# A change to a kernel

A Trainium2 kernel in Tile. Each change is traced through the code before it is run; then its result is given, and at the end why.

## The reference

~~~python
import numpy as np
import jax
import jax.numpy as jnp
def _softmax(x, axis=-1):
    return jax.nn.softmax(x, axis=axis)
def _gelu(x):
    return jax.nn.gelu(x, approximate=True)
def _silu(x):
    return jax.nn.silu(x)
def _sigmoid(x):
    return jax.nn.sigmoid(x)
def _layernorm(x, axis=-1, eps=1e-05):
    m = jnp.mean(x, axis=axis, keepdims=True)
    v = jnp.var(x, axis=axis, keepdims=True)
    return (x - m) / jnp.sqrt(v + eps)
def _scatter_add(tgt, idx, src, axis=0):
    return tgt.at[idx].add(src)
def _segment_sum(src, seg, n):
    return jax.ops.segment_sum(src, seg, n)
kernel_name = 'mk_adaln_ffn_d1_seqx_r4_50c2d7'
def setup_inputs(seed: int=0):
    np.random.seed(seed)
    _w = jnp.asarray
    def _rec_inputs():
        import jax
        import jax.numpy as jnp
        _rk = jax.random.key(seed)
        x = -1.394e-06 + 0.9999 * jax.random.normal(jax.random.fold_in(_rk, 1), (16, 256, 512), jnp.float32)
        _lenS = 256 - jax.random.randint(jax.random.fold_in(_rk, 7), (16,), 0, max(1, 256 // 4) + 1, jnp.int32)
        _lenS2 = 256 - jax.random.randint(jax.random.fold_in(_rk, 8), (16,), 0, max(1, 256 // 4) + 1, jnp.int32)
        cond_2048 = -0.00499425 + 1.0058 * jax.random.normal(jax.random.fold_in(_rk, 11), (16, 512), jnp.float32)
        return (x, cond_2048)
    x, cond_2048 = _rec_inputs()
    def _L0_cond_setup():
        import jax, jax.numpy as jnp
        import numpy as np
        B, T, D = (16, 128, 512)
        key = jax.random.key(seed)
        k0, k1, k2, k3 = jax.random.split(key, 4)
        scale = 1.0 / np.sqrt(D)
        return {'initial_state': jax.random.normal(k0, (B, D), jnp.float32), 'inputs': jax.random.normal(k1, (B, T, D), jnp.float32), 'W_ih': jax.random.normal(k2, (D, 3 * D), jnp.float32) * scale, 'W_hh': jax.random.normal(k3, (D, 3 * D), jnp.float32) * scale, 'b_ih': jnp.zeros((3 * D,), jnp.float32), 'b_hh': jnp.zeros((3 * D,), jnp.float32)}
    _L0_cond_all = _L0_cond_setup()
    _L0_cond_in = {k: v for k, v in _L0_cond_all.items() if k in ('W_ih', 'W_hh', 'b_ih', 'b_hh')}
    del _L0_cond_all
    def _L0_ffn_setup():
        import jax, jax.numpy as jnp
        import numpy as np
        NUM_EXPERTS = 16
        C = 1.0
        key = jax.random.key(seed)
        k1, k2, k3 = jax.random.split(key, 3)
        b, s, h = (4, 512, 512)
        return {'x': jax.random.normal(k1, (b, s, h), dtype=jnp.float32), 'router_w': jax.random.normal(k2, (h, NUM_EXPERTS), dtype=jnp.float32) * 0.02, 'router_b': jnp.zeros((NUM_EXPERTS,), dtype=jnp.float32), 'expert_w': jax.random.normal(k3, (h, h), dtype=jnp.float32) * 0.02, 'expert_b': jnp.zeros((h,), dtype=jnp.float32)}
    _L0_ffn_all = _L0_ffn_setup()
    _L0_ffn_in = {k: v for k, v in _L0_ffn_all.items() if k in ('router_w', 'router_b', 'expert_w', 'expert_b')}
    del _L0_ffn_all
    return {'x': x, 'cond_2048': cond_2048, 'L0_cond_W_ih': _L0_cond_in['W_ih'], 'L0_cond_W_hh': _L0_cond_in['W_hh'], 'L0_cond_b_ih': _L0_cond_in['b_ih'], 'L0_cond_b_hh': _L0_cond_in['b_hh'], 'L0_ffn_router_w': _L0_ffn_in['router_w'], 'L0_ffn_router_b': _L0_ffn_in['router_b'], 'L0_ffn_expert_w': _L0_ffn_in['expert_w'], 'L0_ffn_expert_b': _L0_ffn_in['expert_b']}
def reference(x, cond_2048, L0_cond_W_ih, L0_cond_W_hh, L0_cond_b_ih, L0_cond_b_hh, L0_ffn_router_w, L0_ffn_router_b, L0_ffn_expert_w, L0_ffn_expert_b):
    import jax
    import jax.numpy as jnp
    def _L0_cond_ref(initial_state, inputs, W_ih, W_hh, b_ih, b_hh):
        import jax, jax.numpy as jnp
        import numpy as np
        B, T, D = (16, 128, 512)
        def cell(h, x):
            gi = x @ W_ih + b_ih
            gh = h @ W_hh + b_hh
            i_r, i_z, i_n = jnp.split(gi, 3, axis=-1)
            h_r, h_z, h_n = jnp.split(gh, 3, axis=-1)
            r = jax.nn.sigmoid(i_r + h_r)
            z = jax.nn.sigmoid(i_z + h_z)
            n = jnp.tanh(i_n + r * h_n)
            h_new = (1.0 - z) * n + z * h
            return (h_new, h_new)
        xs = jnp.swapaxes(inputs, 0, 1)
        _, hs = jax.lax.scan(cell, initial_state, xs)
        return jnp.swapaxes(hs, 0, 1)
    def _L0_ffn_ref(x, router_w, router_b, expert_w, expert_b):
        import jax, jax.numpy as jnp
        import numpy as np
        NUM_EXPERTS = 16
        C = 1.0
        b, s, h = x.shape
        bs = b * s
        k = min(int(bs * C / NUM_EXPERTS), bs)
        xf = x.reshape(bs, h)
        logits = xf @ router_w + router_b
        S = jax.nn.softmax(logits, axis=-1)
        G, idx = jax.lax.top_k(S.T, k)
        tokens = xf[idx]
        out = jnp.einsum('ekh,hd->ekd', tokens, expert_w) + expert_b
        weighted = G[..., None] * out
        y = jnp.zeros((bs, h), dtype=x.dtype).at[idx.reshape(-1)].add(weighted.reshape(-1, h))
        return y.reshape(b, s, h)
    x = x + _L0_ffn_ref(_L0_cond_ref(cond_2048, x, L0_cond_W_ih, L0_cond_W_hh, L0_cond_b_ih, L0_cond_b_hh), L0_ffn_router_w, L0_ffn_router_b, L0_ffn_expert_w, L0_ffn_expert_b)
    return x
_drawn_inputs = setup_inputs
def setup_inputs(seed=0):
    import zlib
    import numpy as np
    out = dict(_drawn_inputs(seed))
    spreads = {'L0_cond_b_ih': (0.0, 0.8),
     'L0_cond_b_hh': (0.0, 0.8),
     'L0_ffn_router_b': (0.0, 0.8),
     'L0_ffn_expert_b': (0.0, 0.718)}
    factors = {'cond_2048': 8.0, 'L0_cond_W_hh': 4.561, 'L0_ffn_router_w': 3.627}
    for name, (base, spread) in spreads.items():
        noise = np.random.default_rng([zlib.crc32(name.encode()), seed]).standard_normal(out[name].shape)
        drawn = base * np.exp(spread * noise) if base else spread * noise
        out[name] = jnp.asarray(drawn.astype(out[name].dtype))
    for name, factor in factors.items():
        out[name] = (out[name] * factor).astype(out[name].dtype)
    return out
~~~

## The kernel

This version passes the check below. Parts that the changes do not touch are left out, as marked.

~~~python
from contextlib import ExitStack
import concourse.bass as bass
import concourse.tile as tile
from concourse import mybir
from concourse.masks import make_identity
from concourse._compat import with_exitstack
F32 = mybir.dt.float32
BF16 = mybir.dt.bfloat16
F16 = mybir.dt.float16
I32 = mybir.dt.int32
AF = mybir.ActivationFunctionType
ALU = mybir.AluOpType
AX = mybir.AxisListType
@with_exitstack
def kernel_body(
    ctx: ExitStack,
    tc: tile.TileContext,
    x: bass.AP,
    cond: bass.AP,
    w_ih: bass.AP,
    w_hh: bass.AP,
    b_ih: bass.AP,
# ... lines 23 to 28 left out
):
    nc = tc.nc
    B, T, D = x.shape
    E = router_w.shape[1]
    P = 128
    QD = 32
    KC = D // P
    TG = P // B
    NG = T // TG
    TOPK = min(B * T // E, B * T)
    const = ctx.enter_context(tc.tile_pool(name="const", bufs=1))
    xs = const.tile([P, NG, D], F32, name="xs")
    ht = const.tile([P, NG, KC, P], F32, name="ht")
    HD = D // 2
    ewr = const.tile([P, KC, E + D], F32, name="ewr")
    lg = const.tile([P, E, NG], F32, name="lg")
    eb = const.tile([P, D], F32, name="eb")
    tot = const.tile([P, NG], F32, name="tot")
    QG = NG * E // P
    GH = P // E
    ident = const.tile([P, P], F32, name="ident")
    same_f = const.tile([P, P], F32, name="same_f")
    same_h = const.tile([P, P], F16, name="same_h")
    row_of = const.tile([P, GH], F32, name="row_of")
    ones_b = const.tile([P, B], F32, name="ones_b")
    zero = const.tile([P, QD], BF16, name="zero")
    nc.gpsimd.memset(zero, 0.0)
    def make_masks():
        make_identity(nc, ident)
        nc.gpsimd.memset(ones_b, 1.0)
        shift = GH.bit_length() - 1
        at = xs[:, NG - 7, 0:3].bitcast(I32)
        nc.gpsimd.iota(at[:, 0:1], pattern=[[0, 1]], base=0, channel_multiplier=1)
        nc.vector.tensor_single_scalar(at[:, 1:2], at[:, 0:1], shift, ALU.logical_shift_right)
        nc.vector.tensor_single_scalar(at[:, 2:3], at[:, 0:1], GH - 1, ALU.bitwise_and)
        at_f = xs[:, NG - 8, 0:3]
        nc.vector.tensor_copy(at_f, at)
        to_i = xs[:, NG - 9, 0 : 2 * P].bitcast(I32).rearrange("p (o e h) -> p o e h", o=2, h=GH)
        nc.gpsimd.iota(to_i[:, 0, :, :], pattern=[[1, E], [0, GH]], base=0, channel_multiplier=0)
        nc.gpsimd.iota(to_i[:, 1, :, :], pattern=[[0, E], [1, GH]], base=0, channel_multiplier=0)
        to = xs[:, NG - 10, 0 : 2 * P].rearrange("p (o n) -> p o n", o=2)
        nc.vector.tensor_copy(to, to_i.rearrange("p o e h -> p o (e h)"))
        nc.vector.tensor_scalar(same_f, to[:, 0, :], at_f[:, 1:2], None, ALU.is_equal)
        nc.vector.tensor_copy(same_h, same_f)
        nc.vector.tensor_scalar(row_of, to[:, 1, 0:GH], at_f[:, 2:3], None, ALU.is_equal)
    def begin_sums(bank):
        n = bank.shape[-1]
        for j in range(KC):
            nc.tensor.matmul(
                bank[QD * j : QD * (j + 1)],
                zero,
                zero[:, 0:E].unsqueeze(1).to_broadcast([P, n // E, E]),
                start=True,
                stop=True,
                tile_position=(0, QD * j),
            )
    early_groups = [0, 1, 2] + [g for g in range(KC, NG - KC) if g % KC < 2]
    late_groups = [g for g in range(NG) if g not in early_groups]
    def wide(g):
        return ht[:, g, :, :].rearrange("p k d -> p (k d)")
    ps_m = ctx.enter_context(tc.tile_pool(name="ps_m", bufs=2, space=bass.MemoryType.PSUM))
    def late_part(g, pe, k, cols):
        for j in range(KC):
            q = slice(QD * j, QD * (j + 1))
            nc.tensor.matmul(
                pe[q, cols],
                ht[:, g, k, q],
                ewr[:, k, E:][:, cols],
                start=False,
                stop=(k == KC - 1),
                tile_position=(0, QD * j),
                skip_group_check=True,
            )
# ... lines 102 to 108 left out
    def late_begin(pool):
        g, cols = late_items[len(late_done) + len(late)]
        pe = pool.tile([P, D], F32, name="pe", tag="pe")
        nc.scalar.copy(pe[:, cols], eb[:, cols])
        late.append(pe)
    def late_parts():
        for i, (g, cols) in enumerate(late_items):
# ... lines 116 to 130 left out
    parts = late_parts()
    def expert_for(n):
        for _ in range(n):
            next(parts, None)
    with (
        tc.tile_pool(name="wts", bufs=1) as wts,
        tc.tile_pool(name="xa", bufs=1) as xap,
        tc.tile_pool(name="xT", bufs=2) as xtp,
        tc.tile_pool(name="gates", bufs=1) as gp,
        tc.tile_pool(name="states", bufs=1) as sp,
        tc.tile_pool(name="ps_g", bufs=1, space=bass.MemoryType.PSUM) as ps_g,
    ):
        hs = sp.tile([P, KC, 2 * TG + 1, B], F32, name="hs")
        def slot(s):
            return 1 + (s - 1) % (2 * TG) if s else 0
        wih = wts.tile([P, KC, 3, D], F32, name="wih")
        whh = wts.tile([P, KC, 3, D], F32, name="whh")
        bias = wts.tile([P, 3, P], F32, name="bias")
        nb = wts.tile([P, P], F32, name="nb")
        rb = wts.tile([P, E], F32, name="rb")
        b_raw = xs[0:2, NG - 4 : NG - 1, :]
        b_n = xs[0:1, NG - 1, :]
        c0 = xs[:, NG - 5, 0:P]
        ones = wts.tile([2, QD], F32, name="ones")
        nc.vector.memset(ones, 1.0)
        banks = [ps_g.tile([P, D], F32, name=f"gates{i}") for i in range(6)]
        ra = [bank[:, 0 : 2 * P].rearrange("p (g d) -> p g d", d=P) for bank in banks[0:2]]
        hn = [bank[:, 0 : 2 * P] for bank in banks[2:4]]
        zz = [bank[:, 0:P] for bank in banks[4:6]]
        def quadrant(j, m=QD):
            return slice(QD * j, QD * j + m)
        def columns(ap, j):
            return ap.rearrange("p (c j i) -> p j c i", j=KC, i=QD)[:, j]
        def load_rows(dst, src, form):
            rows = src.rearrange(form, c=KC)
            for h in range(2):
                ks = slice(KC // 2 * h, KC // 2 * (h + 1))
                queues[h].dma_start(out=dst[:, ks, :], in_=rows[:, ks, :])
        xT = {}
        def load_xa(g, xa, j, qs):
            for o in range(2):
                q = QD * j + B * o
                qs[o].dma_start(
                    out=xa[q : q + B],
                    in_=x[:, g * TG + o : (g + 1) * TG : 2, j * P : (j + 1) * P],
                )
        def load_x(g, j, s):
            cols = slice(j * P, (j + 1) * P)
            nc.gpsimd.tensor_copy(xs[0:1, g, cols][:, 0:1], hs[0:1, 0, slot(s), 0:1])
            nc.sync.dma_start(out=xs[:, g, cols], in_=x[:, g * TG : (g + 1) * TG, cols])
        def new_xa():
            return xap.tile([P, TG // 2, P], F32, name="xa")
        def turn_x(g, xa, pairs=slice(0, TG // 2)):
            if g not in xT:
                xT[g] = xtp.tile([P, TG // 2, P], F32, name="xt")
            nc.vector.transpose(
                xT[g][:, pairs, :].rearrange("p q (c r) -> p q c r", c=KC),
                xa[:, pairs, :].rearrange("p q (i c) -> p q c i", c=KC),
            )
        queues = (nc.sync, nc.scalar)
        ET = mybir.EngineType
        xa0 = new_xa()
        xa1 = new_xa()
        with tc.manual_schedule(engines={ET.SP, ET.Activation, ET.Pool}):
            def load_pairs(p, n, queue):
                for j in range(KC):
                    for i in range(n):
                        at = 2 * (p + i)
                        queue.dma_start(
                            out=xa0[quadrant(j), p + i, :],
                            in_=x[:, at : at + 2, j * P : (j + 1) * P].rearrange("b o d -> o b d"),
                        )
            for i, gate in enumerate((0, 2, 1)):
                load_rows(wih[:, :, i, :], w_ih[:, gate * D : (gate + 1) * D], "(p c) n -> p c n")
            for gate in (0, 2, 1):
                load_rows(whh[:, :, gate, :], w_hh[:, gate * D : (gate + 1) * D], "(c p) n -> p c n")
# ... lines 207 to 212 left out
            load_pairs(0, 2, nc.gpsimd)
# ... lines 214 to 218 left out
            load_pairs(2, TG // 2 - 2, nc.sync)
            for j in range(KC):
                load_xa(1, xa1, j, (nc.sync, nc.sync))
# ... lines 222 to 225 left out
        def biases(i):
            for dst, rows in (
                (ra[i][:, 0, :], b_raw[:, 0, :]),
                (ra[i][:, 1, :], b_raw[0:1, 2, :]),
                (hn[i][:, 0:P], b_n),
                (zz[i], b_raw[:, 1, :]),
            ):
                for j in range(KC):
                    nc.tensor.matmul(
                        dst[quadrant(j)],
                        ones[0 : rows.shape[0]],
                        columns(rows, j),
                        start=False,
                        stop=True,
                        tile_position=(0, QD * j),
                        skip_group_check=True,
                    )
        turned = gp.tile([P, P], F32, name="nT")
        def of_step(ap, odd):
            return ap.rearrange("p (c q b) -> p c q b", q=2, b=B)[:, :, odd, :]
        def gather(g):
            n = TG - 1 if g == NG - 1 else TG
            at = slot(g * TG + 1)
            for k in range(KC):
                nc.gpsimd.tensor_copy(
                    ht[:, g, k, :].rearrange("p (b t) -> p b t", t=TG)[:, :, 0:n],
                    hs[:, k, at : at + n, :].rearrange("p t b -> p b t"),
                )
        def logits(pl, ks, groups=range(KC), t=slice(0, TG)):
            by_t = lambda ap: ap.rearrange("p (b t) -> p b t", t=TG)[:, :, t]
            for k in ks:
                for g in groups:
                    q = quadrant(g % KC, E)
                    n = slice(0, P) if t == slice(0, TG) else None
                    nc.tensor.matmul(
                        pl[q, n] if n else by_t(pl[q]),
                        ewr[:, k, 0:E],
                        ht[:, g, k, n] if n else by_t(ht[:, g, k, :]),
                        start=False,
                        stop=(k == KC - 1),
                        tile_position=(0, QD * (g % KC)),
                        skip_group_check=True,
                    )
        def last_logits(pl):
            j = KC - 1
            for k in range(KC):
                nc.tensor.matmul(
                    pl[quadrant(j, E)].rearrange("p (b t) -> p b t", t=TG)[:, :, TG - 1],
                    ewr[:, k, 0:E],
                    hs[:, k, slot(T), :],
                    start=False,
                    stop=(k == KC - 1),
                    tile_position=(0, QD * j),
                    skip_group_check=True,
                )
                if k == KC // 2 - 1:
                    expert_for(1)
        def less_max(h, pl):
            l = gp.tile([P, KC, QD], F32, name="l")
            nc.vector.transpose(l.rearrange("p c e -> p (c e)"), pl)
            nc.vector.tensor_tensor(
                l[:, :, 0:E], l[:, :, 0:E], rb.unsqueeze(1).to_broadcast([P, KC, E]), ALU.add
            )
            mx = gp.tile([P, KC], F32, name="mx")
            nc.vector.tensor_reduce(mx, l[:, :, 0:E], AX.X, ALU.max)
            nc.vector.tensor_tensor(
                lg[:, :, KC * h : KC * (h + 1)],
                l[:, :, 0:E].rearrange("p c e -> p e c"),
                mx.unsqueeze(1).to_broadcast([P, E, KC]),
                ALU.subtract,
            )
        def softmax(gs, stage):
            w = lg[:, :, gs]
            if stage == 0:
                nc.scalar.activation(w, w, AF.Exp)
            elif stage == 1:
                nc.vector.tensor_reduce(tot[:, gs], w.rearrange("p e g -> p g e"), AX.X, ALU.add)
            elif stage == 2:
                nc.vector.reciprocal(tot[:, gs], tot[:, gs])
            else:
                n = gs.stop - gs.start
                nc.vector.tensor_tensor(w, w, tot[:, gs].unsqueeze(1).to_broadcast([P, E, n]), ALU.mult)
        pes = {}
        def expert_begin(g):
            pes[g] = ps_m.tile([P, D], F32, name="pe", tag="pe")
            nc.scalar.copy(pes[g], eb)
        def expert(g, unit):
            quarter, k = divmod(unit, KC)
            at = P * quarter
            for j in range(KC):
                nc.tensor.matmul(
                    pes[g][quadrant(j), at : at + P],
                    ht[:, g, k, quadrant(j)],
                    ewr[:, k, E + P * quarter : E + P * (quarter + 1)],
                    start=False,
                    stop=(k == KC - 1),
                    tile_position=(0, QD * j),
                    skip_group_check=True,
                )
        def expert_done(g, half):
            d = slice(HD * half, HD * (half + 1))
            to = xs[:, NG - 4, :] if g == 0 else wide(g)
            nc.vector.tensor_copy(to[:, d], pes[g][:, d])
        def preset_first(p):
            nc.scalar.copy(ra[p % 2], bias[:, 0:2, :])
        def preset_rest(p):
            nc.scalar.copy(hn[p % 2][:, 0:P], nb)
            if p % (KC * TG // 2) == TG + 1:
                nc.scalar.copy(
                    hn[p % 2][:, P:].rearrange("p (c e) -> p c e", e=QD),
                    zero.unsqueeze(1).to_broadcast([P, KC, QD]),
                )
            nc.scalar.copy(zz[p % 2], bias[:, 2, :])
        def x_part(p, k, z):
            g, pair = divmod(p, TG // 2)
            lhs = xT[g][:, pair, QD * k : QD * (k + 1)]
            for j in range(KC):
                q = quadrant(j)
                dst, rhs = (
                    (zz[p % 2][q], columns(wih[:, k, 2, :], j))
                    if z
                    else (ra[p % 2][q], columns(wih[:, k, 0:2, :].rearrange("p g d -> p (g d)"), j))
                )
                nc.tensor.matmul(
                    dst, lhs, rhs, start=False, stop=(k == KC - 1), tile_position=(0, QD * j), skip_group_check=True
                )
        def h_part(s, gate, ks):
            p, odd = divmod(s, 2)
            m = QD if odd else B
            dst, gate_ = {"r": (ra[p % 2][:, 0, :], 0), "z": (zz[p % 2], 1), "n": (hn[p % 2][:, 0:P], 2)}[gate]
            for k in ks:
                lhs = hs[:, k, slot(s) - odd : slot(s) + 1, :].rearrange("p t b -> p (t b)")
                for j in range(KC):
                    nc.tensor.matmul(
                        dst[quadrant(j, m)],
                        lhs,
                        columns(whh[:, k, gate_, :], j),
                        start=False,
                        stop=(k == KC - 1),
                        tile_position=(0, QD * j),
                        skip_group_check=True,
                    )
        idles = [ps_m.tile([P, D], F32, name="idle", tag="pe") for _ in range(2)]
        def keep_clock(n):
            for i in range(n):
                begin_sums(idles[i % 2])
        with tc.manual_schedule(engines={ET.PE, ET.DVE}):
            for bank in banks:
                begin_sums(bank)
            keep_clock(22)
            biases(1)
            biases(0)
            nc.vector.tensor_copy(bias[:, 0:2, :], ra[1])
            nc.vector.tensor_copy(nb, hn[1][:, 0:P])
            nc.vector.tensor_copy(bias[:, 2, :], zz[1])
            keep_clock(12)
            for pair in range(2):
                turn_x(0, xa0, slice(pair, pair + 1))
            for z in (False, True):
                for pair in range(2):
                    for k in range(KC):
                        x_part(pair, k, z)
            keep_clock(2)
            nc.vector.transpose(turned, c0)
            nc.vector.tensor_copy(hs[:, :, 0, :], of_step(turned, 0))
        make_masks()
        xa_next = xa1
        first, second = range(KC // 2), range(KC // 2, KC)
        with tc.manual_schedule(engines={ET.PE, ET.Activation, ET.DVE, ET.Pool, ET.SP}):
            seen = gp.tile([1, 8], F32, name="seen")
# ... lines 396 to 398 left out
            for s in range(T):
# ... lines 400 to 405 left out
                r = gp.tile([P, P], F32, name=f"r{odd}")
                nc.scalar.activation(r, ra[p % 2][:, 0, :], AF.Sigmoid)
                if not odd and 0 < p < T // 2 - 1:
# ... lines 409 to 412 left out
                if 2 <= s < T - 2:
                    for k in range(3, KC) if odd else range(3):
                        x_part(p + 1, k, False)
                    if odd:
                        for k in range(KC):
                            x_part(p + 1, k, True)
                apart = g and g % KC == 0 and c < 2
                taken = done.pop(0) if done else None
                if apart:
                    logits(hn[(p + 1) % 2][:, P:], (2 * c, 2 * c + 1), range(g - KC, g))
                else:
                    while units and n_units - len(units) < s - TG + 1:
# ... lines 425 to 429 left out
                if s == T - 2:
                    logits(hn[0][:, P:], range(KC), range(NG - KC, NG - 1))
                if s == T - 1:
                    logits(hn[0][:, P:], range(KC), range(NG - 1, NG), slice(0, TG - 1))
                if s >= T - 2:
                    expert_for(2)
# ... lines 436 to 439 left out
                t, nT, zT = (
                    [gp.tile([P, P // 2], F32, name=f"{name}{half}") for half in range(2)]
                    for name in (f"t{odd}", "nT", "zT")
                )
                u, v = (
                    [gp.tile([P, KC // 2, B], F32, name=f"{name}{half}") for half in range(2)]
                    for name in ("u", "v")
                )
                zs = gp.tile([P, P], F32, name=f"zs{odd}")
                for half, cols, ks in halves:
                    nc.vector.tensor_tensor(t[half], r[:, cols], hn[p % 2][:, cols], ALU.mult)
                for half, cols, ks in halves:
                    nc.vector.tensor_tensor(t[half], t[half], ra[p % 2][:, 1, cols], ALU.add)
# ... lines 453 to 455 left out
                if not odd and 0 < p < T // 2 - 1:
                    preset_rest(p + 1)
                def turn_n(half):
                    nc.vector.transpose(nT[half], t[half])
                def turn_z(half):
                    nc.vector.transpose(zT[half], zs[:, halves[half][1]])
                def less_n(half):
                    nc.vector.tensor_tensor(
                        u[half], hs[:, halves[half][2], slot(s), :], of_step(nT[half], odd), ALU.subtract
                    )
                def by_z(half):
                    nc.vector.tensor_tensor(v[half], u[half], of_step(zT[half], odd), ALU.mult)
                def plus_n(half):
                    nc.vector.tensor_tensor(
                        hs[:, halves[half][2], slot(s + 1), :], v[half], of_step(nT[half], odd), ALU.add
                    )
# ... lines 472 to 476 left out
                if s == 1:
                    turn_x(0, xa0, slice(2, TG // 2))
                if apart and odd:
                    less_max(g // KC - 1, hn[(p + 1) % 2][:, P:])
                    if g == KC:
                        nc.gpsimd.tensor_copy(wide(0), xs[:, NG - 4, :])
# ... lines 483 to 486 left out
                if c == 3 and g + 1 < NG:
                    turn_x(g + 1, xa_next)
                if c < KC:
                    load_x(g, c, s)
                elif g + 2 < NG:
                    if c == KC:
                        xa_next = new_xa()
                    j = c - KC
                    nc.gpsimd.tensor_copy(xa_next[quadrant(j), 0, 0:1], hs[quadrant(j), 0, slot(s), 0:1])
                    load_xa(g + 2, xa_next, j, (nc.sync, nc.sync))
                if s == T - 2:
                    gather(NG - 1)
                if s in (T - 6, T - 4):
                    late_begin(ps_m)
            last_logits(hn[0][:, P:])
# ... lines 502 to 504 left out
            expert_for(10)
            old, new = slice(0, NG - KC), slice(NG - KC, NG)
            softmax(old, 0)
            less_max(NG // KC - 1, hn[0][:, P:])
# ... lines 509 to 515 left out
    with (
        tc.tile_pool(name="route", bufs=1) as rt,
        tc.tile_pool(name="work", bufs=2) as wk,
        tc.tile_pool(name="ps_s", bufs=1, space=bass.MemoryType.PSUM) as ps_s,
        tc.tile_pool(name="ps_n", bufs=1, space=bass.MemoryType.PSUM) as ps_n,
        tc.tile_pool(name="ps_e", bufs=4, space=bass.MemoryType.PSUM) as ps_e,
    ):
        late_pool.append(ps_e)
        sT = rt.tile([P, QG * P], F32, name="sT")
        ge = rt.tile([P, QG * P], BF16, name="ge")
        at_least = rt.tile([P, QG * P], F32, name="at_least")
        by_row = lambda ap: ap.rearrange("p (q b t) -> p b q t", q=QG, b=B)
        by_step = lambda ap: ap.rearrange("p b (q t) -> p b q t", q=QG)
        def count(at, name):
            cnt = wk.tile([P, 1], F16, name=name)
            with nc.allow_low_precision("whole numbers up to a row's length, exact in float16"):
                nc.vector.tensor_scalar(
                    ge, sT, at.bitcast(F32), None, ALU.is_ge, ALU.add, accum_out=cnt
                )
            return cnt
        def by_bits(known, high, low, counts, meanwhile):
            below = (1 << low) - 1
            cand = wk.tile([P, 1], I32, name="cand")
            nc.vector.memset(cand, known | 1 << high)
            for bit in range(high, low - 1, -1):
# ... lines 541 to 544 left out
                off = wk.tile([P, 1], I32, name="off")
                nc.vector.tensor_scalar(off, n, float(TOPK), float(1 << bit), ALU.is_lt, ALU.mult)
                nxt = wk.tile([P, 1], I32, name="cand")
# ... lines 548 to 556 left out
        def above(counts):
            n = counts.shape[-1]
            too_few = rt.tile([P, n], F32, name="too_few")
            nc.vector.tensor_copy(too_few, counts)
            nc.vector.scalar_tensor_tensor(too_few, too_few, float(TOPK), too_few, ALU.is_lt, ALU.mult)
            room = rt.tile([P, 1], F32, name="room")
            nc.vector.tensor_reduce(room, too_few, AX.X, ALU.max)
            nc.vector.tensor_scalar(room, room, -1.0, float(TOPK), ALU.mult, ALU.add)
            return room
        def sum_weights(q, pg):
            nc.tensor.matmul(pg[:, q, :], at_least[:, q * P : (q + 1) * P], row_of, start=True, stop=True)
        def gate_of(pg):
            gate = rt.tile([P, NG], F32, name="gate")
            nc.vector.tensor_copy(
                gate.rearrange("p (h q) -> p h q", q=QG), pg.rearrange("p q h -> p h q")
            )
            return gate
        def store(g, sums, gate, cols=whole):
            nc.vector.scalar_tensor_tensor(
                xs[:, g, cols], sums[:, cols], gate[:, g : g + 1], xs[:, g, cols], ALU.mult, ALU.add
            )
            nc.sync.dma_start(out=out[:, g * TG : (g + 1) * TG, cols], in_=xs[:, g, cols])
        HIGH, LOW, KNOWN = 27, 13, 3 << 28
        NTOP = 8
        flag = rt.tile([1, 1], I32, name="flag")
        order = rt.tile([P, NTOP], F32, name="order")
        for i in range(NTOP):
            nc.gpsimd.memset(order[:, i : i + 1], float(i + 1))
        with tc.manual_schedule(engines={ET.PE, ET.Activation, ET.DVE}):
            bank = ps_s.tile([P, D], F32, name="bank", tag="s")
# ... lines 587 to 589 left out
            ps_last = ps_n.tile([P, P], F32, name="ps_last", tag="n")
# ... lines 591 to 601 left out
            most = rt.tile([P, NTOP], F32, name="most")
            nc.vector.max(out=most, in_=at_least)
            spread = rt.tile([P, GH, NTOP], F32, name="spread")
# ... lines 605 to 611 left out
            all_most = ps_n.tile([P, GH * NTOP], F32, name="all_most", tag="n")
# ... lines 613 to 616 left out
            kth = rt.tile([P, 1], F32, name="kth")
# ... lines 618 to 629 left out
            for i, (g, cols) in enumerate(items):
# ... lines 631 to 633 left out
                if step == 1:
                    n = ps_n.tile([P, 1], F32, name="n", tag="n")
                    nc.tensor.matmul(n, same_h, cnt, start=True, stop=True)
                elif step == 2:
                    n_wrong = ps_n.tile([1, 1], F32, name="n_wrong", tag="n")
# ... lines 639 to 642 left out
                elif step == 1:
                    wrong = wk.tile([P, 1], F16, name="wrong")
# ... lines 645 to 648 left out
        with tc.If(again > 0):
            before_f = rt.tile([P, P], F32, name="before_f")
            of_row = rt.tile([P, 1], F32, name="of_row")
            steps = rt.tile([P, GH], F32, name="steps")
# ... lines 653 to 660 left out
            keep = rt.tile([P, B, QG * TG], F32, name="keep")
# ... lines 662 to 667 left out
            eq = rt.tile([P, B, QG * TG], F32, name="eq")
            nc.vector.tensor_scalar(by_step(eq), by_row(sT), kth, None, ALU.is_equal)
            rank = rt.tile([P, B, QG * TG], F32, name="rank")
# ... lines 671 to 678 left out
            row = rt.tile([P, B], F32, name="row")
            nc.vector.tensor_scalar(row, rank[:, :, QG * TG - 1], -1.0, None, ALU.mult)
            upto = rt.tile([P, B], F32, name="upto")
            nc.vector.tensor_tensor_scan(upto, ones_b, row, 0.0, ALU.mult, ALU.add)
            nc.vector.tensor_tensor(upto, upto, row, ALU.subtract)
            n_first = ps_n.tile([P, B], F32, name="n_first", tag="n")
# ... lines 685 to 688 left out
            last = rt.tile([P, B], F32, name="last")
# ... lines 690 to 699 left out
            for g in range(NG):
                sums = wide(g)
                if (g, 0) in late_sums:
                    sums = ps_e.tile([P, D], F32, name="pe", tag="pe")
# ... lines 704 to 707 left out
_INS = [
# ... lines 709 to 711 left out
_OUTS = [((16, 256, 512), "float32")]
def kernel(**inputs):
# ... lines 714 to 720 left out
    for name in _INS:
        a = _np.ascontiguousarray(inputs[name])
        arrays[f"in_{name}_dram"] = a
        args.append(nc.dram_tensor(f"in_{name}_dram", a.shape, _mybir.dt.from_np(a.dtype), kind="ExternalInput").ap())
    for i, (shape, dtype) in enumerate(_OUTS):
        dt = _mybir.dt.from_np(_np.dtype(dtype))
        args.append(nc.dram_tensor(f"out_{i}_dram", shape, dt, kind="ExternalOutput").ap())
# ... lines 728 to 733 left out
~~~

## The check

Each version is built for the chip and then run in the instruction-level simulator with its race detector on. The run must end, and the outputs must be finite and agree with the reference within bounds. A version can fail by a data race, a semaphore race, a deadlock, NaN or inf, wrong values, a read of memory that it has not written, or a refusal by the build. The simulator fills memory that was never written with NaN and refuses most reads of bytes that still belong to an earlier tile. Tile gives a tile its slot at its first write; tiles of one tag take their slots in the order in which the code first writes them, while other ready work may be reordered; a deadlock over slots is found when the kernel is built.

## Change 1, to the kernel above

~~~diff
--- before.py
+++ after.py
@@ -57,16 +57,16 @@
         make_identity(nc, ident)
         nc.gpsimd.memset(ones_b, 1.0)
         shift = GH.bit_length() - 1
-        at = xs[:, NG - 7, 0:3].bitcast(I32)
+        at = xs[:, RING - 3, 0:3].bitcast(I32)
         nc.gpsimd.iota(at[:, 0:1], pattern=[[0, 1]], base=0, channel_multiplier=1)
         nc.vector.tensor_single_scalar(at[:, 1:2], at[:, 0:1], shift, ALU.logical_shift_right)
         nc.vector.tensor_single_scalar(at[:, 2:3], at[:, 0:1], GH - 1, ALU.bitwise_and)
-        at_f = xs[:, NG - 8, 0:3]
+        at_f = xs[:, RING - 2, 0:3]
         nc.vector.tensor_copy(at_f, at)
-        to_i = xs[:, NG - 9, 0 : 2 * P].bitcast(I32).rearrange("p (o e h) -> p o e h", o=2, h=GH)
+        to_i = xs[:, RING - 2, P : 3 * P].bitcast(I32).rearrange("p (o e h) -> p o e h", o=2, h=GH)
         nc.gpsimd.iota(to_i[:, 0, :, :], pattern=[[1, E], [0, GH]], base=0, channel_multiplier=0)
         nc.gpsimd.iota(to_i[:, 1, :, :], pattern=[[0, E], [1, GH]], base=0, channel_multiplier=0)
-        to = xs[:, NG - 10, 0 : 2 * P].rearrange("p (o n) -> p o n", o=2)
+        to = xs[:, RING - 3, P : 3 * P].rearrange("p (o n) -> p o n", o=2)
         nc.vector.tensor_copy(to, to_i.rearrange("p o e h -> p o (e h)"))
         nc.vector.tensor_scalar(same_f, to[:, 0, :], at_f[:, 1:2], None, ALU.is_equal)
         nc.vector.tensor_copy(same_h, same_f)
@@ -82,8 +82,10 @@
                 stop=True,
                 tile_position=(0, QD * j),
             )
-    early_groups = [0, 1, 2] + [g for g in range(KC, NG - KC) if g % KC < 2]
+    early_groups = list(range(16))
     late_groups = [g for g in range(NG) if g not in early_groups]
+    AHEAD = 6
+    RING = NG - 5
     def wide(g):
         return ht[:, g, :, :].rearrange("p k d -> p (k d)")
     ps_m = ctx.enter_context(tc.tile_pool(name="ps_m", bufs=2, space=bass.MemoryType.PSUM))
@@ -145,18 +147,21 @@
             return 1 + (s - 1) % (2 * TG) if s else 0
         wih = wts.tile([P, KC, 3, D], F32, name="wih")
         whh = wts.tile([P, KC, 3, D], F32, name="whh")
-        bias = wts.tile([P, 3, P], F32, name="bias")
-        nb = wts.tile([P, P], F32, name="nb")
+        bias = wts.tile([P, 4, P], F32, name="bias")
+        ring = xs[:, RING:, :].rearrange("p g d -> p (g d)")[:, 0 : AHEAD * 3 * P].rearrange(
+            "p (s g d) -> p s g d", g=3, d=P
+        )
         rb = wts.tile([P, E], F32, name="rb")
-        b_raw = xs[0:2, NG - 4 : NG - 1, :]
-        b_n = xs[0:1, NG - 1, :]
-        c0 = xs[:, NG - 5, 0:P]
+        b_raw = xs[0:2, RING - 8 : RING - 5, :]
+        b_n = xs[0:1, RING - 5, :]
+        c0 = xs[:, RING - 4, 0:P]
         ones = wts.tile([2, QD], F32, name="ones")
         nc.vector.memset(ones, 1.0)
-        banks = [ps_g.tile([P, D], F32, name=f"gates{i}") for i in range(6)]
-        ra = [bank[:, 0 : 2 * P].rearrange("p (g d) -> p g d", d=P) for bank in banks[0:2]]
-        hn = [bank[:, 0 : 2 * P] for bank in banks[2:4]]
-        zz = [bank[:, 0:P] for bank in banks[4:6]]
+        r_bank, n_bank, z_bank, x_bank0, x_bank1, l_bank = banks = [
+            ps_g.tile([P, D], F32, name=f"gates{i}") for i in range(6)
+        ]
+        rr, hn, zz = ([bank[:, P * i : P * (i + 1)] for i in range(2)] for bank in (r_bank, n_bank, z_bank))
+        lgt = l_bank[:, 0:P]
         def quadrant(j, m=QD):
             return slice(QD * j, QD * j + m)
         def columns(ap, j):
@@ -189,53 +194,43 @@
             )
         queues = (nc.sync, nc.scalar)
         ET = mybir.EngineType
-        xa0 = new_xa()
-        xa1 = new_xa()
+        xa0, xa1, xa2 = (xs[:, RING - 11 + i, :].rearrange("p (q d) -> p q d", d=P) for i in range(3))
         with tc.manual_schedule(engines={ET.SP, ET.Activation, ET.Pool}):
-            def load_pairs(p, n, queue):
-                for j in range(KC):
-                    for i in range(n):
-                        at = 2 * (p + i)
-                        queue.dma_start(
-                            out=xa0[quadrant(j), p + i, :],
-                            in_=x[:, at : at + 2, j * P : (j + 1) * P].rearrange("b o d -> o b d"),
-                        )
-            for i, gate in enumerate((0, 2, 1)):
-                load_rows(wih[:, :, i, :], w_ih[:, gate * D : (gate + 1) * D], "(p c) n -> p c n")
-            for gate in (0, 2, 1):
-                load_rows(whh[:, :, gate, :], w_hh[:, gate * D : (gate + 1) * D], "(c p) n -> p c n")
+            def load_gates(dst, src, gates, form):
+                for i, gate in gates:
+                    load_rows(dst[:, :, i, :], src[:, gate * D : (gate + 1) * D], form)
+            load_gates(wih, w_ih, [(0, 0), (1, 2)], "(p c) n -> p c n")
+            for j in range(KC):
+                load_xa(0, xa0, j, (queues[j // 2], queues[j // 2]))
+            load_gates(wih, w_ih, [(2, 1)], "(p c) n -> p c n")
+            load_gates(whh, w_hh, [(0, 0), (2, 2), (1, 1)], "(c p) n -> p c n")
             for dst, src in (
                 (b_raw[0:1], b_ih.rearrange("(o g d) -> o g d", o=1, d=D)),
                 (b_raw[1:2], b_hh.rearrange("(o g d) -> o g d", o=1, d=D)),
                 (b_n, b_hh[2 * D :].rearrange("(o d) -> o d", o=1)),
             ):
                 nc.gpsimd.dma_start(out=dst, in_=src)
-            load_pairs(0, 2, nc.gpsimd)
+            for j in range(KC):
+                load_xa(1, xa1, j, (nc.gpsimd, nc.gpsimd))
             nc.gpsimd.memset(c0, 0.0)
             for j in range(KC):
                 nc.gpsimd.dma_start(
                     out=c0[QD * j : QD * j + B, :].rearrange("b (c i) -> b c i", c=KC), in_=columns(cond, j)
                 )
-            load_pairs(2, TG // 2 - 2, nc.sync)
             for j in range(KC):
-                load_xa(1, xa1, j, (nc.sync, nc.sync))
+                load_xa(2, xa2, j, (nc.sync, nc.sync))
             nc.sync.dma_start(out=ewr[:, :, E:], in_=expert_w.rearrange("(c p) n -> p c n", c=KC))
             nc.sync.dma_start(out=ewr[:, :, 0:E], in_=router_w.rearrange("(c p) n -> p c n", c=KC))
             nc.gpsimd.dma_start(out=rb, in_=router_b.rearrange("(o e) -> o e", o=1).to_broadcast([P, E]))
             nc.sync.dma_start(out=eb, in_=expert_b.rearrange("(o d) -> o d", o=1).to_broadcast([P, D]))
-        def biases(i):
-            for dst, rows in (
-                (ra[i][:, 0, :], b_raw[:, 0, :]),
-                (ra[i][:, 1, :], b_raw[0:1, 2, :]),
-                (hn[i][:, 0:P], b_n),
-                (zz[i], b_raw[:, 1, :]),
-            ):
+        def biases(bank):
+            for i, rows in enumerate((b_raw[:, 0, :], b_raw[0:1, 2, :], b_raw[:, 1, :], b_n)):
                 for j in range(KC):
                     nc.tensor.matmul(
-                        dst[quadrant(j)],
+                        bank[quadrant(j), P * i : P * (i + 1)],
                         ones[0 : rows.shape[0]],
                         columns(rows, j),
-                        start=False,
+                        start=(i == 0),
                         stop=True,
                         tile_position=(0, QD * j),
                         skip_group_check=True,
@@ -324,35 +319,40 @@
                 )
         def expert_done(g, half):
             d = slice(HD * half, HD * (half + 1))
-            to = xs[:, NG - 4, :] if g == 0 else wide(g)
+            to = xs[:, RING - 1, :] if g == 0 else wide(g)
             nc.vector.tensor_copy(to[:, d], pes[g][:, d])
         def preset_first(p):
-            nc.scalar.copy(ra[p % 2], bias[:, 0:2, :])
+            nc.scalar.copy(rr[p % 2], ring[:, p % AHEAD, 0, :])
         def preset_rest(p):
-            nc.scalar.copy(hn[p % 2][:, 0:P], nb)
+            nc.scalar.copy(hn[p % 2], bias[:, 3, :])
             if p % (KC * TG // 2) == TG + 1:
                 nc.scalar.copy(
-                    hn[p % 2][:, P:].rearrange("p (c e) -> p c e", e=QD),
+                    lgt.rearrange("p (c e) -> p c e", e=QD),
                     zero.unsqueeze(1).to_broadcast([P, KC, QD]),
                 )
-            nc.scalar.copy(zz[p % 2], bias[:, 2, :])
-        def x_part(p, k, z):
+            nc.scalar.copy(zz[p % 2], ring[:, p % AHEAD, 2, :])
+        def x_part(p, k, bank, gates=slice(0, 3), start=True):
             g, pair = divmod(p, TG // 2)
             lhs = xT[g][:, pair, QD * k : QD * (k + 1)]
+            at = slice(P * gates.start, P * gates.stop)
             for j in range(KC):
-                q = quadrant(j)
-                dst, rhs = (
-                    (zz[p % 2][q], columns(wih[:, k, 2, :], j))
-                    if z
-                    else (ra[p % 2][q], columns(wih[:, k, 0:2, :].rearrange("p g d -> p (g d)"), j))
-                )
                 nc.tensor.matmul(
-                    dst, lhs, rhs, start=False, stop=(k == KC - 1), tile_position=(0, QD * j), skip_group_check=True
-                )
+                    bank[quadrant(j), at],
+                    lhs,
+                    columns(wih[:, k, gates, :].rearrange("p g d -> p (g d)"), j),
+                    start=start and k == 0,
+                    stop=(k == KC - 1),
+                    tile_position=(0, QD * j),
+                    skip_group_check=True,
+                )
+        def x_done(p, bank):
+            nc.vector.tensor_tensor(
+                ring[:, p % AHEAD, :, :], bank[:, 0 : 3 * P].rearrange("p (g d) -> p g d", d=P), bias[:, 0:3, :], ALU.add
+            )
         def h_part(s, gate, ks):
             p, odd = divmod(s, 2)
             m = QD if odd else B
-            dst, gate_ = {"r": (ra[p % 2][:, 0, :], 0), "z": (zz[p % 2], 1), "n": (hn[p % 2][:, 0:P], 2)}[gate]
+            dst, gate_ = {"r": (rr[p % 2], 0), "z": (zz[p % 2], 1), "n": (hn[p % 2], 2)}[gate]
             for k in ks:
                 lhs = hs[:, k, slot(s) - odd : slot(s) + 1, :].rearrange("p t b -> p (t b)")
                 for j in range(KC):
@@ -369,27 +369,39 @@
         def keep_clock(n):
             for i in range(n):
                 begin_sums(idles[i % 2])
-        with tc.manual_schedule(engines={ET.PE, ET.DVE}):
+        with tc.manual_schedule(engines={ET.PE, ET.Activation, ET.DVE}):
             for bank in banks:
                 begin_sums(bank)
-            keep_clock(22)
-            biases(1)
-            biases(0)
-            nc.vector.tensor_copy(bias[:, 0:2, :], ra[1])
-            nc.vector.tensor_copy(nb, hn[1][:, 0:P])
-            nc.vector.tensor_copy(bias[:, 2, :], zz[1])
             keep_clock(12)
-            for pair in range(2):
-                turn_x(0, xa0, slice(pair, pair + 1))
-            for z in (False, True):
-                for pair in range(2):
-                    for k in range(KC):
-                        x_part(pair, k, z)
-            keep_clock(2)
+            held = (r_bank, n_bank, z_bank, x_bank0, x_bank1, l_bank)
+            def x_gate(p, gate):
+                for k in range(KC):
+                    x_part(p, k, held[p], slice(gate, gate + 1), start=False)
+            for pair in range(AHEAD):
+                turn_x(pair // (TG // 2), (xa0, xa1)[pair // (TG // 2)], slice(pair % (TG // 2), pair % (TG // 2) + 1))
+            for pairs, gate in (
+                ((0, 1), 0), ((0, 1), 1), ((2, 3), 0), ((2, 3), 1), ((0, 1), 2), ((2, 3), 2),
+            ):
+                for p in pairs:
+                    x_gate(p, gate)
+                if pairs == (2, 3) and gate == 0:
+                    b_bank = idles[0]
+                    biases(b_bank)
+                    nc.vector.tensor_copy(bias, b_bank.rearrange("p (g d) -> p g d", d=P))
+                if gate == 2:
+                    for p in pairs:
+                        x_done(p, held[p])
             nc.vector.transpose(turned, c0)
             nc.vector.tensor_copy(hs[:, :, 0, :], of_step(turned, 0))
+            preset_first(0)
+            preset_rest(0)
+            for p in (4, 5):
+                for k in range(KC):
+                    x_part(p, k, held[p], start=False)
+                x_done(p, held[p])
+            turn_x(1, xa1, slice(2, TG // 2))
         make_masks()
-        xa_next = xa1
+        xa_next = xa2
         first, second = range(KC // 2), range(KC // 2, KC)
         with tc.manual_schedule(engines={ET.PE, ET.Activation, ET.DVE, ET.Pool, ET.SP}):
             seen = gp.tile([1, 8], F32, name="seen")
@@ -404,35 +416,38 @@
                     h_part(s, "n", ks)
                 h_part(s, "z", range(KC))
                 r = gp.tile([P, P], F32, name=f"r{odd}")
-                nc.scalar.activation(r, ra[p % 2][:, 0, :], AF.Sigmoid)
-                if not odd and 0 < p < T // 2 - 1:
+                nc.scalar.activation(r, rr[p % 2], AF.Sigmoid)
+                if not odd and p < T // 2 - 1:
                     preset_first(p + 1)
                 nc.vector.tensor_copy(seen[0:1, s % 8 : s % 8 + 1], r[0:1, 0:1])
                 if g and c == 0:
                     gather(g - 1)
-                if 2 <= s < T - 2:
-                    for k in range(3, KC) if odd else range(3):
-                        x_part(p + 1, k, False)
-                    if odd:
-                        for k in range(KC):
-                            x_part(p + 1, k, True)
+                x_for = p + AHEAD if p + AHEAD < T // 2 else None
+                x_bank = (x_bank0, x_bank1)[p % 2]
+                if x_for:
+                    for k in second if odd else first:
+                        x_part(x_for, k, x_bank)
                 apart = g and g % KC == 0 and c < 2
                 taken = done.pop(0) if done else None
                 if apart:
-                    logits(hn[(p + 1) % 2][:, P:], (2 * c, 2 * c + 1), range(g - KC, g))
+                    logits(lgt, (2 * c, 2 * c + 1), range(g - KC, g))
                 else:
-                    while units and n_units - len(units) < s - TG + 1:
+                    due = (min(s, T - 2 * AHEAD) - TG + 1) * 6 // 7 + 6 * max(s - (T - 2 * AHEAD) + 1, 0)
+                    while units and n_units - len(units) < due:
                         g_, unit = units.pop(0)
                         expert(g_, unit)
                         if unit == 15:
                             done += [(g_, 0), (g_, 1)]
                             break
                 if s == T - 2:
-                    logits(hn[0][:, P:], range(KC), range(NG - KC, NG - 1))
+                    logits(lgt, range(KC), range(NG - KC, NG - 1))
                 if s == T - 1:
-                    logits(hn[0][:, P:], range(KC), range(NG - 1, NG), slice(0, TG - 1))
+                    logits(lgt, range(KC), range(NG - 1, NG), slice(0, TG - 1))
+                if s == T - 2:
+                    begin_sums(x_bank0)
+                    begin_sums(x_bank1)
                 if s >= T - 2:
-                    expert_for(2)
+                    expert_for(4)
                 halves = [
                     (half, slice(QD * ks[0], QD * (ks[-1] + 1)), slice(ks[0], ks[-1] + 1))
                     for half, ks in enumerate((first, second))
@@ -449,11 +464,11 @@
                 for half, cols, ks in halves:
                     nc.vector.tensor_tensor(t[half], r[:, cols], hn[p % 2][:, cols], ALU.mult)
                 for half, cols, ks in halves:
-                    nc.vector.tensor_tensor(t[half], t[half], ra[p % 2][:, 1, cols], ALU.add)
+                    nc.vector.tensor_tensor(t[half], t[half], ring[:, p % AHEAD, 1, cols], ALU.add)
                 for half, cols, ks in halves:
                     nc.scalar.activation(t[half], t[half], AF.Tanh)
                 nc.scalar.activation(zs, zz[p % 2], AF.Sigmoid)
-                if not odd and 0 < p < T // 2 - 1:
+                if not odd and p < T // 2 - 1:
                     preset_rest(p + 1)
                 def turn_n(half):
                     nc.vector.transpose(nT[half], t[half])
@@ -474,38 +489,44 @@
                     (by_z, 0), (plus_n, 0), (turn_z, 1), (by_z, 1), (plus_n, 1),
                 ):
                     f(half)
+                if odd and x_for:
+                    x_done(x_for, x_bank)
                 if s == 1:
-                    turn_x(0, xa0, slice(2, TG // 2))
+                    turn_x(2, xa2)
                 if apart and odd:
-                    less_max(g // KC - 1, hn[(p + 1) % 2][:, P:])
+                    less_max(g // KC - 1, lgt)
                     if g == KC:
-                        nc.gpsimd.tensor_copy(wide(0), xs[:, NG - 4, :])
+                        nc.gpsimd.tensor_copy(wide(0), xs[:, RING - 1, :])
                 if taken:
                     expert_done(*taken)
                 if units and units[0][1] == 0 and units[0][0] not in pes and s >= TG - 1:
                     expert_begin(units[0][0])
-                if c == 3 and g + 1 < NG:
-                    turn_x(g + 1, xa_next)
-                if c < KC:
-                    load_x(g, c, s)
-                elif g + 2 < NG:
-                    if c == KC:
+                gx, cx = divmod(s + 2 * AHEAD, TG)
+                if cx == 3 and gx + 1 < NG:
+                    turn_x(gx + 1, xa_next)
+                if c >= KC:
+                    if g < RING:
+                        load_x(g, c - KC, s)
+                if cx >= KC and gx + 2 < NG:
+                    if cx == KC:
                         xa_next = new_xa()
-                    j = c - KC
+                    j = cx - KC
                     nc.gpsimd.tensor_copy(xa_next[quadrant(j), 0, 0:1], hs[quadrant(j), 0, slot(s), 0:1])
-                    load_xa(g + 2, xa_next, j, (nc.sync, nc.sync))
+                    load_xa(gx + 2, xa_next, j, (nc.sync, nc.sync))
                 if s == T - 2:
                     gather(NG - 1)
-                if s in (T - 6, T - 4):
+                if s in (T - 3, T - 1):
                     late_begin(ps_m)
-            last_logits(hn[0][:, P:])
+            last_logits(lgt)
             nc.vector.tensor_copy(
                 ht[:, NG - 1, :, :].rearrange("p k (b t) -> p k b t", t=TG)[:, :, :, TG - 1], hs[:, :, slot(T), :]
             )
-            expert_for(10)
+            for g in range(RING, NG):
+                nc.sync.dma_start(out=xs[:, g, :], in_=x[:, g * TG : (g + 1) * TG, :])
+            expert_for(6)
             old, new = slice(0, NG - KC), slice(NG - KC, NG)
             softmax(old, 0)
-            less_max(NG // KC - 1, hn[0][:, P:])
+            less_max(NG // KC - 1, lgt)
             softmax(old, 1)
             softmax(new, 0)
             softmax(old, 2)
~~~

### Trace

1. Hunks, with B=16, T=256, D=512, E=16, KC=4, TG=8, NG=32, RING=27, AHEAD=6.
- Mask scratch moves to `xs` groups 24 and 25.
- `early_groups` becomes 0..15; `AHEAD` and `RING` are new.
- `bias` has 4 gates, `nb` goes; `ring` lies on `xs[:, 27:]`; `b_raw` on groups 19..21, `b_n` 22, `c0` 23; `rr`, `hn`, `zz` each put two parities in one bank; `lgt` is in `l_bank`.
- `xa0..xa2` are `xs` groups 16..18; the loads are reordered.
- `biases(bank)` fills one bank with `start=(i == 0)`.
- `expert_done` scratch is group 26; presets read `ring`; `x_part` gains `start`; `x_done` is new.
- The prologue computes pairs 0..5 in `held`.
- The loop computes x six pairs ahead in `x_bank0/1`; the expert pace is `due`; `begin_sums` runs at T-2; `expert_for(4)`.
- `load_x` moves to c>=4, g<27; xa loads go by `gx, cx`; `late_begin` runs at T-3 and T-1; groups 27..31 load after the loop; `expert_for(6)`.

2. Shapes and space. `ring` takes 6·3·128 = 2304 of 5·512 = 2560 columns. Each xa view is 4×128 = 512. `bias` grows by 512 B while `nb` (512 B) goes. PSUM stays 6+2 banks. In `x_part` with three gates, `columns` gives 12×32 = 384 moving columns against a 384-column output, inside one bank. `AHEAD` and `RING` are bound before `make_masks()` is called.

3. Written-bits in the prologue. The Trainium skill, "PSUM — Partial Sum Buffer", states that a first matmul clears the bits of the whole bank on the quadrants it writes and sets them on its own columns, and that engine writes leave the bits alone. `begin_sums(bank)` writes zeros to all 512 columns on four quadrants, so all bits are set. `x_gate` with `start=False` adds onto zero in each `held[p]`, for columns 0:384. `biases(idles[0])` clears at i=0, and i=1..3 then overwrite where the bits are clear. The order r, n_ih, z, n_hh matches the `wih` slots (0, 2, 1) and `bias[:, 3, :]`. `bias` is copied after the third tuple entry, before the first `x_done` at the fifth.

4. Presets over held banks. `preset_first(0)` and `preset_rest(0)` write `rr[0]`, `hn[0]`, `zz[0]` after `x_done` of pairs 0..2 has read those banks. No `start=True` touches `r_bank`, `n_bank` or `z_bank` again, so `h_part` adds onto the ScalarE seed. `l_bank` holds pair 5's sums, so is `lgt` zeroed before use? `p % 16 == 9` fires with arguments 9, 25, ..., 121, at s=16, 48, ..., 240. `logits` runs at s=32/33, 64/65, ..., 224/225 and 254/255, and each use has a zeroing after the previous `less_max`. Closed by that condition.

5. Ring slots. `x_done(p+6)` at odd s writes slot p%6, placed after that step's `ring[:, p % AHEAD, 1, cols]` read. The r and z parts of pair p were copied at s=2p-2. The last `x_for` is 127 (p=121, s=243). In-loop `x_part` has `start` at k=0 on even s, covers 384 columns, and finishes on odd s.

6. xT and xa. Group 0 is fully turned in the prologue, and group 1 in two parts. With `bufs=2`, xT[2] at s=1 needs xT[0]'s slot, and its readers (pairs 0..3) are all in the prologue. At s=0, gx=1 and cx=4: `new_xa()` loads group 3 over s=0..3. The turn at cx==3 first fires at s=7 (gx=2), giving `turn_x(3, xa_next)`, which holds group 3. The next `new_xa()` comes at s=8, after that read. Group 2 is first used at p=2 (s=4) and group 3 at s=12. xT[3] reuses xT[1]'s slot, last read at s=3. Group 31 turns at s=231. The slot order has no cycle.

7. Scratch in `xs`. Groups 16..25 are read by s=1 or in `make_masks` and reloaded from s=132. Group 26 is read at s=33 and reloaded at s=212. Groups 27..31 load after the last `ring` read, which Tile orders by its access history.

8. Early experts. Unit 15 is a group's last, so 16 groups give 256 units; the building of `units` is left out. `due` = (s-7)·6//7 reaches 203 at s=244 before the added term, then grows by 6 per step: 209, ..., 251 (s=251), 257 (s=252). Up to group 12, group g starts near s=7+18.7g, after `gather` at 8(g+1). Group 0 starts at s=9. `expert_done` overwrites `wide(g)`, so logits must come first: group 1 finishes near s=44 (logits at 32/33), group 4 near s=100 (64/65). Group 14 ends at unit 240 (s=250) and is taken at 251/252. Group 15 begins at the end of s=250. At s=251 it runs units up to 251, and at s=252 the rest. `done` is then popped at s=253 and s=254, both inside the loop.

9. The `pe` slots of `ps_m`. Group g takes the slot of group g-2, with the idles first. `late_begin` at s=253 takes group 14's slot, released at s=252. `late_begin` at s=255 takes group 15's slot, released at s=254. `expert_for(4)` at s=254 and s=255 precedes the second `late_begin`. Whether those 8 parts stay within one item lies in `late_parts`, which is left out.

10. Written-bits of those slots. `expert_begin` and `late_begin` seed with `nc.scalar.copy` and then run `start=False`, so the bits must be set on all 512 columns. For idles[0], `biases` clears the bank at i=0, but i=0..3 write columns 0:128 through 384:512 on every quadrant, so all bits are set again. The `eb` seed survives.

11. `begin_sums(x_bank0/1)` at s=254 follows the last `x_done` at s=243. It leaves both banks fully set for later pools. In-loop `start` had left columns 384:512 clear. After the `with` block, `ps_s`, `ps_n` and `ps_e` (1+1+4 banks) take the six gate banks, and `ps_e` tiles are seeded the same way. All six end with every bit set, since `l_bank` and the r/n/z banks were never cleared.

12. Shared banks. ScalarE now writes `rr[(p+1)%2]` in the bank where TensorE writes `rr[p%2]`, and likewise `hn` with VectorE reading. Each bank is one tile, and Tile serializes same-bank pairs of two engines within a tensor. The added edges follow program order, so they form no cycle under `manual_schedule`. `x_done` has one PSUM input and one SBUF input on VectorE, which is legal. `load_xa` on `nc.gpsimd` is a plain float32 copy into SBUF.

13. Weighing. No printed line shows a fault. The forecast is a pass. The riskiest new access is the ScalarE seed of a `pes` tile in the bank that `biases` cleared; it is closed by `bank[quadrant(j), P * i : P * (i + 1)]` covering all four column blocks. The remaining doubt lies in `late_parts` and the building of `units`, which are left out.

Verdict before the run: it passes the check (chance of passing: 66 in 100).

### Result

The version passed the check. It also gave the right result on a Trainium2 chip.

## Why change 1 passed

A near version gave wrong values:

~~~text
output 0 (16, 256, 512): relative error 5.418e-02 (under 2e-2 is asked for); farthest at (7, 192, 388): -1.0196908712387085 for 2.128605365753174
~~~

From that version to this one:

~~~diff
--- before.py
+++ after.py
@@ -332,5 +332,5 @@
                 )
             nc.scalar.copy(zz[p % 2], ring[:, p % AHEAD, 2, :])
-        def x_part(p, k, bank, gates=slice(0, 3)):
+        def x_part(p, k, bank, gates=slice(0, 3), start=True):
             g, pair = divmod(p, TG // 2)
             lhs = xT[g][:, pair, QD * k : QD * (k + 1)]
@@ -341,5 +341,5 @@
                     lhs,
                     columns(wih[:, k, gates, :].rearrange("p g d -> p (g d)"), j),
-                    start=(k == 0 and at.start == 0),
+                    start=start and k == 0,
                     stop=(k == KC - 1),
                     tile_position=(0, QD * j),
@@ -371,9 +371,11 @@
                 begin_sums(idles[i % 2])
         with tc.manual_schedule(engines={ET.PE, ET.Activation, ET.DVE}):
-            keep_clock(18)
+            for bank in banks:
+                begin_sums(bank)
+            keep_clock(12)
             held = (r_bank, n_bank, z_bank, x_bank0, x_bank1, l_bank)
             def x_gate(p, gate):
                 for k in range(KC):
-                    x_part(p, k, held[p], slice(gate, gate + 1))
+                    x_part(p, k, held[p], slice(gate, gate + 1), start=False)
             for pair in range(AHEAD):
                 turn_x(pair // (TG // 2), (xa0, xa1)[pair // (TG // 2)], slice(pair % (TG // 2), pair % (TG // 2) + 1))
@@ -396,5 +398,5 @@
             for p in (4, 5):
                 for k in range(KC):
-                    x_part(p, k, held[p])
+                    x_part(p, k, held[p], start=False)
                 x_done(p, held[p])
             turn_x(1, xa1, slice(2, TG // 2))
@@ -442,4 +444,7 @@
                 if s == T - 1:
                     logits(lgt, range(KC), range(NG - 1, NG), slice(0, TG - 1))
+                if s == T - 2:
+                    begin_sums(x_bank0)
+                    begin_sums(x_bank1)
                 if s >= T - 2:
                     expert_for(4)
~~~

The weak place is a PSUM bank seeded by `nc.scalar.copy(pe[:, cols], eb[:, cols])` and then summed into with `start=False`. The deciding rule is from the Trainium skill, "PSUM — Partial Sum Buffer". A group's first matmul clears the written-bits of the whole bank on its quadrants, engine writes leave the bits alone, and a later matmul overwrites where a bit is clear.

`x_part` writes only columns 0:384. In the near version, `start=(k == 0 and at.start == 0)` cleared all six gate banks in the prologue and `x_bank0/1` again in the loop, leaving columns 384:512 clear. The recurrence was unharmed, because `rr`, `hn`, `zz` and `lgt` lie within columns 0:256. `ps_e` later takes four of those banks, and the first `late_part` to write such a bank's columns 384:512 overwrites the `eb` seed there, so `expert_b` is lost in those columns.

The message fits: (7, 192, 388) has column 388, above 384, and step 192 is in group 24, a late group. That group 24 met such a bank is not shown; the message names no bank and `late_parts` is partly left out. Nor does the message show that the lost bias makes up the whole difference of 3.15 at that element.

This version runs `begin_sums(bank)` on all six banks and keeps `start=False` in the prologue. It repeats `begin_sums` on `x_bank0` and `x_bank1` at `s == T - 2`. The earlier kernel's `x_part` never used `start=True`. Each of these lines removed alone: not run.

The trace in hindsight. Step 11 decided it, resting on step 3: it saw columns 384:512 left clear by the in-loop `start`, restored at s=254, and followed the six banks into `ps_s`, `ps_n` and `ps_e`, four of them into `ps_e`. Step 13 ranked the seed in the bank that `biases` cleared riskiest, whereas the near version's error points at the `ps_e` seeds of step 11.

Steps 8 and 9 rested on the left-out building of `units` and on `late_parts`. Step 11 inferred from the printed `late_begin` how `ps_e` tiles are seeded. The pass settles both open doubts for these inputs: the expert pace and the `expert_for(4)` parts around the second `late_begin`.

To carry over. When a change adds `start=True` to matmuls that write only part of a PSUM bank, follow that bank into every later tile or pool that seeds it from ScalarE or VectorE and accumulates with `start=False`. Check that a matmul has written all the seeded columns since the last clear.
